# A change to a kernel

A Trainium2 kernel in raw Bass. Each change is traced through the code before it is run; then its result is given, and at the end why.

## The inputs

The reference program's inputs, by name, type and shape:

~~~text
x: float32 [32, 64, 256]
cond_64: float32 [32, 64]
mask_BxS_bf1: bool [32, 64]
L0_cond_g_norm: float32 [256]
L0_cond_Wq: float32 [256, 1024]
L0_cond_Wkv: float32 [256, 128]
L0_cond_q_scale: float32 [64]
L0_cond_k_scale: float32 [64]
L0_cond_null_attn_bias: float32 [16]
L0_cond_w0: float32 [1, 256]
L0_cond_b0: float32 [256]
L0_cond_g0: float32 [256]
L0_cond_w1: float32 [256, 256]
L0_cond_b1: float32 [256]
L0_cond_g1: float32 [256]
L0_cond_w2: float32 [256, 16]
L0_cond_b2: float32 [16]
L0_cond_Wout: float32 [1024, 256]
L0_cond_g_out: float32 [256]
L0_attn_Wq: float32 [256, 256]
L0_attn_Wk: float32 [256, 256]
L0_attn_Wv: float32 [256, 256]
L0_attn_Wo: float32 [256, 256]
L0_attn_decay_logit: float32 []
L0_attn_out_scale: float32 []
L0_cond2_wt: float32 [8, 256]
L0_cond2_wg: float32 [8, 64]
L0_cond2_w_gate: float32 [8, 256, 128]
L0_cond2_w_up: float32 [8, 256, 128]
L0_cond2_w_down: float32 [8, 128, 256]
L0_cond2_sw_gate: float32 [256, 256]
L0_cond2_sw_up: float32 [256, 256]
L0_cond2_sw_down: float32 [256, 256]
L0_ffn_W1: float32 [256, 1024]
L0_ffn_b1: float32 [1024]
L0_ffn_W2: float32 [1024, 256]
L0_ffn_b2: float32 [256]
~~~

## The kernel

This version passes the check below. Parts that the changes do not touch are left out, as marked.

~~~python
import concourse.bass as bass
from concourse import mybir
from contextlib import ExitStack
F32 = mybir.dt.float32
F32R = mybir.dt.float32r
U32 = mybir.dt.uint32
I32 = mybir.dt.int32
U8 = mybir.dt.uint8
ALU = mybir.AluOpType
ACT = mybir.ActivationFunctionType
AX_X = mybir.AxisListType.X
P = 128
B, S, D = (32, 64, 256)
T = B * S
NT = T // P
KD = D // P
H, DH = (16, 64)
HP = H // 2
NK = S + 1
QKV = H * DH + 2 * DH
NB3 = 3
QB = QKV // NB3
QH = QB // DH
PB = QH // 2
E, M = (8, 128)
# ... lines 26 to 31 left out
TG = GT // P
SB = GT // S
BATCHES = ((0, 8), (8, 8))
# ... lines 35 to 44 left out
BANK = 512
LATE = FB + E + B + KD * E
def adaln_attention_ffn(nc, a, out):
    ctx = ExitStack()
    with ctx:
        def sb(name, shape, dt=F32, scope=ctx):
            return scope.enter_context(nc.sbuf_tensor(name, shape, dt))
# ... lines 52 to 87 left out
        with ExitStack() as first:
            def s1(name, shape, dt=F32):
                return sb(name, shape, dt, first)
# ... lines 91 to 93 left out
            wout_h = s1('wout_h', [P, HP, D], F32R)
            wout_l = s1('wout_l', [P, HP, D], F32R)
# ... lines 96 to 100 left out
            bias = s1('bias', [P, H, NK])
            biasm = s1('biasm', [P, H, NK])
            mneg = s1('mneg', [P, NT, NK])
            decay = s1('decay', [P, P])
            colsc = s1('colsc', [P, 32])
            half = s1('half', [P, H + 1])
# ... lines 107 to 115 left out
            sq = s1('sq', [P, H + 1, DH])
            ss = s1('ss', [P, H + 1])
            sc = s1('sc', [P, H + 1])
            rn = s1('rn', [P, H + 1])
# ... lines 120 to 127 stand in the diff
            mx = s1('mx', [P, H])
            pe = s1('pe', [P, H, NK])
            den = s1('den', [P, H])
            rden = s1('rden', [P, H])
            pr = s1('pr', [P, H * S])
            zn = s1('zn', [P, 2, D])
            znT = s1('znT', [P, KD, P])
            uT = s1('uT', [P, KD, P])
# ... lines 136 to 139 left out
            with ExitStack() as early2:
# ... lines 141 to 146 left out
                w2p = s2('w2p', [P, KD, H])
                relT = s2('relT', [H, 2 * DH])
                goutr = s2('goutr', [P, D])
                nulls = s2('nulls', [P, 2 * DH + H])
                nkB, nullb, nvr = nulls[:, 0:DH], nulls[:, DH:DH + H], nulls[0:2, DH + H:2 * DH + H]
                nksq = s2('nksq', [P, DH])
                mask_u = s2('mask_u', [P, NT, S], U8)
                zeros = s2('zeros', [P, 2, 2, P])
            pT_h = s1('pT_h', [P, HP, P], F32R)
            pT_l = s1('pT_l', [P, HP, P], F32R)
            oT_h = s1('oT_h', [P, HP, P], F32R)
            oT_l = s1('oT_l', [P, HP, P], F32R)
# ... lines 159 to 180 left out
        with ExitStack() as routing:
            lg = sb('lg', [P, NT, E], scope=routing)
            score = sb('score', [P, NT, E], scope=routing)
# ... lines 184 to 215 left out
        bank = [ctx.enter_context(nc.psum_tensor(f'bank{i}', [P, BANK], F32)) for i in range(8)]
        xdram = nc.dram_tensor('slot_x', (ROWS, D), F32, kind='Internal')
        ydram = nc.dram_tensor('slot_y', (SLOTS * P, D), F32, kind='Internal')
        rel_dram = nc.dram_tensor('rel_scratch', (H, S, S), F32, kind='Internal')
        sems = {}
        for n in '''ld_x0 ld_x1 ld_x2 ld_rows ld_qkv ld_q2 ld_out ld_att ld_mlp ld_cols ld_mask ld_late st_rel ld_bias ld_u ld_f st_out
                    pc vc p_const p_tables p_ln    v_zero v_null  v_ln v_hn
                    v_rawqkv v_lower v_fold   v_decay  v_lin
# ... lines 224 to 230 stand in the diff
                    ohs rank_t pos tab st_zero st_x ld_xq0 ld_xq1 ld_xq2 ld_xq3 st_y0 st_y1 ld_g0 ld_g1 ld_g2 ld_g3
                    bx_t bxh bxl bgu_t bg ba bh bht_t bhh bhl bdn_t by
# ... lines 233 to 235 left out
        def upto(name):
            counted[name] = counted.get(name, 0) + 1
            return counted[name]
        def due(count):
            return max(count, 0) if isinstance(count, int) else count
        def settle(e):
            e.memset(carrier[:, :], 0.0)
        GN, GO, KSC, QSC, DLG, OSC, NKC, NVC, G0, G1, B2C, NSS, NRN, KQS, LNV, LNR, GOS, NKK, NX, MXN, ABX, EXA, LNA, LND, EX1 = (0, 2, 4, 5, 6, 7, 8, 9, 10, 12, 14, 15, 16, 17, 18, 19, 20, 22, 23, 24, 25, 26, 27, 28, 29)
# ... lines 244 to 250 stand in the diff
        SPLIT0 = 0
        def at_step(mapping, i):
            if isinstance(i, int) and i in mapping:
                mapping[i]()
        def pipeline(e, body, after={}):
# ... lines 256 to 265 left out
        def batch_of(g):
            return [b for b, (t0, n) in enumerate(BATCHES) if t0 <= g * TG < t0 + n][0]
        def batch_bank(b):
            return bank[1 if b % 2 == 0 else 0]
        def x_parts(g, k):
            h, l = (x1A_h, x1A_l) if g < 2 else (x1B_h, x1B_l)
            at_g = slice(g % 2 * GT, (g % 2 + 1) * GT)
# ... lines 273 to 281 left out
        def split_passes(e, dst, stat, mov, start, stop, **kw):
            e.matmul(dst, stat[0], mov[0], start=start, stop=False, **kw)
            e.matmul(dst, stat[0], mov[1], start=False, stop=False, **kw)
            return e.matmul(dst, stat[1], mov[0], start=False, stop=stop, **kw)
# ... lines 286 to 292 left out
        def _(e):
# ... lines 294 to 299 left out
            e.dma_start(colsc[:, 0:B2C + 1], a['cols']).then_inc(sems['ld_cols'], 16)
            e.dma_start(nulls[:, :], a['nulls'].to_broadcast([P, 2 * DH + H])).then_inc(sems['ld_cols'], 16)
            e.dma_start(raw_qkv[:, :, H * DH:QKV], kp('c_Wkv')).then_inc(sems['ld_qkv'], 16)
            e.dma_start(raw_qkv[:, :, 2 * QB:H * DH], kp('c_Wq')[:, :, 2 * QB:H * DH]).then_inc(sems['ld_qkv'], 16)
            e.dma_start(raw_qkv[:, :, 0:2 * QB], kp('c_Wq')[:, :, 0:2 * QB]).then_inc(sems['ld_q2'], 16)
# ... lines 305 to 315 left out
            for b in range(2):
                e.dma_start(bias[b * S:(b + 1) * S, :, 0:S], rel_dram.ap().rearrange('h i j -> i h j')).then_inc(sems['ld_bias'], 16)
# ... lines 318 to 335 left out
            with e.Fori(0, ZPARTS) as x:
                e.wait_ge(sems['unit'], due(x + NS))
                load_unit(gate_e, up_e, down_e, bass.ds(x, 1))
                e.dma_start(zero_v[bass.ds(x, 1), :, :, :].rearrange('c p q d -> p (c q) d'), zrow[:, :].rearrange('p (o d) -> p o d', o=1).to_broadcast([P, ROWS // P // ZPARTS, D])).then_inc(sems['st_zero'], 16)
# ... lines 340 to 374 left out
        def _(e):
            def diagonal(t, pattern, base, cm):
                return e.affine_select(out=t, in_=t, compare_op=ALU.not_equal, fill=1.0, base=base, pattern=pattern, channel_multiplier=cm)
            e.memset(half[:, :], -0.5).then_inc(sems['pc'], 1)
            e.wait_ge(sems['pc'], upto('pc'))
            e.memset(posrow[:, :], 1.0).then_inc(sems['pc'], 1)
            e.wait_ge(sems['pc'], upto('pc'))
            e.iota(posrow[0:1, 0:DH], pattern=[[-1, DH]], base=S - 1, channel_multiplier=0, allow_small_or_imprecise_dtypes=True).then_inc(sems['pc'], 1)
            e.wait_ge(sems['pc'], upto('pc'))
            e.memset(ident[:, :], 0.0).then_inc(sems['pc'], 1)
            e.wait_ge(sems['pc'], upto('pc'))
            diagonal(ident[:, :], [[-1, P]], 0, 1).then_inc(sems['pc'], 1)
            e.wait_ge(sems['pc'], upto('pc'))
            def position_norm(n):
                e.wait_ge(sems['v_ln'], due(n + 1))
                e.tensor_tensor(col(LNR, DH), col(LNV, DH), half[0:DH, 0:1], ALU.pow).then_inc(sems['p_ln'], 1)
                e.wait_ge(sems['p_ln'], upto('p_ln'))
            def constants():
                e.memset(zeros[:, :, :, :], 0.0).then_inc(sems['pc'], 1)
                e.wait_ge(sems['pc'], upto('pc'))
                before = mneg[:, 0:2, 0:S]
                e.memset(before, 1.0).then_inc(sems['pc'], 1)
                e.wait_ge(sems['pc'], upto('pc'))
                e.tensor_copy(ones[:, :].rearrange('p (a b) -> p a b', b=S), before).then_inc(sems['pc'], 1)
                e.wait_ge(sems['pc'], upto('pc'))
                e.affine_select(out=before, in_=before, compare_op=ALU.is_gt, fill=0.0, base=0, pattern=[[S, 2], [1, S]], channel_multiplier=-1).then_inc(sems['pc'], 1)
# ... lines 401 to 408 stand in the diff
                e.wait_ge(sems['pc'], upto('pc'))
            def late_constants():
                e.wait_ge(sems['ld_mask'], 16 * 1)
                e.tensor_scalar(mneg[:, :, 0:S], mask_u[:, :, :], -1.0, BIG, ALU.add, ALU.mult).then_inc(sems['pc'], 1)
                e.wait_ge(sems['pc'], upto('pc'))
                e.memset(zrow[:, :], 0.0).then_inc(sems['pc'], 1)
                e.wait_ge(sems['pc'], upto('pc'))
                e.memset(cg[:, :, :, :], 0.0).then_inc(sems['pc'], 1)
                e.wait_ge(sems['pc'], upto('pc'))
                e.memset(pair_of[:, :], 0.0).then_inc(sems['pc'], 1)
                e.wait_ge(sems['pc'], upto('pc'))
                diagonal(pair_of[:, :].rearrange('p (a b) -> p a b', b=S), [[-1, 2], [0, S]], 0, 1).then_inc(sems['pc'], 1)
                e.wait_ge(sems['pc'], upto('pc'))
                e.iota(iota_j[:, :], pattern=[[1, SLOTS]], base=0, channel_multiplier=0, allow_small_or_imprecise_dtypes=True).then_inc(sems['pc'], 1)
                e.wait_ge(sems['pc'], upto('pc'))
                for n in range(WORD):
                    e.memset(powers[:, :].rearrange('p (w n) -> p w n', n=WORD)[:, :, n:n + 1], float(E ** n)).then_inc(sems['pc'], 1)
                    e.wait_ge(sems['pc'], upto('pc'))
                for b in range(NB):
                    e.memset(rmask[b][:, :, :], 1.0).then_inc(sems['pc'], 1)
                    e.wait_ge(sems['pc'], upto('pc'))
                    e.memset(rmask[b][:, :, 0:1], 0.0).then_inc(sems['pc'], 1)
                    e.wait_ge(sems['pc'], upto('pc'))
                e.iota(decay[:, :], pattern=[[-1, P]], base=-1, channel_multiplier=1, allow_small_or_imprecise_dtypes=True).then_inc(sems['pc'], 1)
                e.wait_ge(sems['pc'], upto('pc'))
                e.iota(iota_e[:, :], pattern=[[1, E]], base=0, channel_multiplier=0, allow_small_or_imprecise_dtypes=True).then_inc(sems['p_const'], 1)
                e.wait_ge(sems['p_const'], upto('p_const'))
            def after_norm0():
# ... lines 437 to 439 left out
                e.tensor_tensor(col(NRN), col(NSS), half[:, 0:1], ALU.pow).then_inc(sems['p_tables'], 1)
# ... lines 441 to 453 stand in the diff
            def first_bias():
# ... lines 455 to 457 left out
            def after_first_scores():
# ... lines 459 to 461 left out
                e.wait_ge(sems['v_rawqkv'], due(NB3))
            def mask_decay():
                e.wait_ge(sems['a_decay'], 3)
                e.affine_select(out=decay[:, :], in_=decay[:, :], compare_op=ALU.is_gt, fill=0.0, base=0, pattern=[[-1, P]], channel_multiplier=1).then_inc(sems['pc'], 1)
                e.wait_ge(sems['pc'], upto('pc'))
                e.memset(decay[S:P, 0:S], 0.0).then_inc(sems['p_tables'], 1)
                e.wait_ge(sems['p_tables'], upto('p_tables'))
            def after_second_scores():
                e.wait_ge(sems['v_lower'], 1)
            def mask_bias(i):
                e.wait_ge(sems['sim'], due(NB3 * i))
                e.tensor_tensor(biasm[:, :, :], bias[:, :, :], (mneg[:, i:i + 1, :] if isinstance(i, int) else mneg[:, bass.ds(i, 1), :]).to_broadcast([P, H, NK]), ALU.add).then_inc(sems['biasm'], 1)
            def split_unit(u):
                e.wait_ge(sems['unit_h'], due(u + 1))
                e.tensor_tensor(at_tile(wu_l, u), stage[:, :], at_tile(wu_h, u).bitcast(F32), ALU.subtract).then_inc(sems['unit'], 1)
# ... lines 477 to 494 stand in the diff
                    e.wait_ge(sems['pT_t'], due(2 * (i - 1)))
                    e.tensor_tensor(pr[:, :].rearrange('p (h k) -> p h k', h=H), pe[:, :, 0:S], rden[:, :].rearrange('p (h o) -> p h o', o=1).to_broadcast([P, H, S]), ALU.mult).then_inc(sems['pr'], 1)
# ... lines 497 to 502 left out
                if live(0):
                    e.wait_ge(sems['mx'], due(i + 1))
                    e.tensor_tensor(sim[:, :, :], sim[:, :, :], mx[:, :].rearrange('p (h o) -> p h o', o=1).to_broadcast([P, H, NK]), ALU.subtract).then_inc(sems['simc'], 1)
# ... lines 506 to 512 stand in the diff
                    e.wait_ge(sems['xn'], due(i + 2))
# ... lines 514 to 518 left out
            for b, (t0, n) in enumerate(BATCHES):
# ... lines 520 to 539 left out
        def _(e):
# ... lines 541 to 550 left out
            def qkv_upper(c):
                for k in range(KD):
                    last = e.activation(wqkv_h[:, k, c * QB:(c + 1) * QB], raw_qkv[:, k, c * QB:(c + 1) * QB], ACT.Copy, scale=col(GN + k))
# ... lines 554 to 562 left out
            def wout_upper():
                e.wait_ge(sems['ld_out'], 16 * 1)
                e.activation(wout_h[:, :, :], raw_out[:, :, :], ACT.Copy).then_inc(sems['a_wouth'], 1)
                e.wait_ge(sems['a_wouth'], upto('a_wouth'))
            def wvo_upper():
                e.wait_ge(sems['v_fold'], 2 + KD)
                e.activation(wvo_h[:, :, :], wvo_f[:, :, :], ACT.Copy).then_inc(sems['a_tables'], 1)
                e.wait_ge(sems['a_tables'], upto('a_tables'))
            before_squares = {-1: before_first_squares, 0: wvo_upper, NT: lambda: x_upper(1)}
            def decay_exp():
                e.wait_ge(sems['v_decay'], 1)
                e.activation(col(EXA), col(ABX), ACT.Exp, scale=-1.0).then_inc(sems['a_decay'], 1)
                e.wait_ge(sems['a_decay'], upto('a_decay'))
            def decay_log():
                e.wait_ge(sems['v_decay'], 2)
                e.activation(col(LNA), col(EX1), ACT.Ln).then_inc(sems['a_decay'], 1)
                e.wait_ge(sems['a_decay'], upto('a_decay'))
            def decay_power():
                e.wait_ge(sems['v_decay'], 3)
                e.activation(decay[:, :], decay[:, :], ACT.Exp, scale=col(LND)).then_inc(sems['a_decay'], 1)
                e.wait_ge(sems['a_decay'], upto('a_decay'))
            def wt_upper():
                e.wait_ge(sems['ld_late'], 16 * 2)
                e.activation(wt_h[:, :, :], wt_raw[:, :, :], ACT.Copy).then_inc(sems['a_tables'], 1)
# ... lines 587 to 593 stand in the diff
                if live(1):
                    e.wait_ge(sems['xnT'], due(i + 2))
                    e.wait_ge(sems['qkv'], due(NB3 * (i + 1)))
                    e.activation(xnT_h[:, :, :], bank[0][:, 0:D].rearrange('p (k t) -> p k t', k=KD), ACT.Copy).then_inc(sems['xnT_h'], 1)
                if live(-3):
                    e.wait_ge(sems['rt_t'], due(i - 2))
                    e.wait_ge(sems['vo_t'], due(i - 3))
                    e.activation(rT_h[:, :, :], bank[7][:, 0:D].rearrange('p (k t) -> p k t', k=KD), ACT.Copy).then_inc(sems['rT_h'], 1)
                if live(-1):
                    e.wait_ge(sems['av_t'], due(2 * (i - 1)))
                    for c in range(2):
                        e.wait_ge(sems['pT_t'], due(2 * (i - 1) + c + 1))
                        e.activation(pT_h[:, 4 * c:4 * c + 4, :], bank[4 + c][:, :].rearrange('p (b t) -> p b t', b=4), ACT.Copy).then_inc(sems['pT_h'], 1)
                def z_copy():
                    e.wait_ge(sems['znT_t'], due(i - 1))
                    e.wait_ge(sems['sc_t'], due(i - 2))
# ... lines 610 to 616 stand in the diff
                        e.activation(sq[:, QH * c:QH * c + n, :], bank[1 + c][:, 0:n * DH].rearrange('p (h d) -> p h d', d=DH), ACT.Square).then_inc(sems['sq'], 1)
                        if m == 1 and live(-2):
# ... lines 619 to 621 left out
                if live(-1):
                    e.wait_ge(sems['wo_t'], due(i - 1))
                    for b in range(2):
                        e.wait_ge(sems['av_t'], due(2 * (i - 1) + b + 1))
                        e.activation(oT_h[:, :, b * S:(b + 1) * S], bank[6 + b][:, :].rearrange('p (c t) -> p c t', c=HP), ACT.Identity, bias=col(NVC)).then_inc(sems['oT_h'], 1)
                if live(0):
                    e.wait_ge(sems['simc'], due(i + 1))
                    e.wait_ge(sems['pr'], due(i))
                    e.activation(pe[:, :, :], sim[:, :, :], ACT.Exp).then_inc(sems['pe'], 1)
                if live(1):
                    e.wait_ge(sems['av_t'], due(2 * i))
                    e.wait_ge(sems['qkv'], due(NB3 * (i + 2)))
# ... lines 634 to 639 stand in the diff
                if part is not None and part[1] == 0:
                    u = part[0]
                    e.wait_ge(sems['ld_u'], 48 * (u + 1))
                    e.activation(at_tile(wu_h, u), stage[:, :], ACT.Copy).then_inc(sems['unit_h'], 1)
            def split_dense(c):
                e.wait_ge(sems['ld_f'], 16 * (2 if c < KD else 4))
                dst = w1_h[:, c, :] if c < KD else w2_h[:, (c - KD) * 4:(c - KD) * 4 + 4, :].rearrange('p k n -> p (k n)')
                e.activation(dst, fstage[:, c % 2, :], ACT.Copy).then_inc(sems['f_h'], 1)
            def x_upper(g):
                for k in range(KD):
                    e.wait_ge(sems['x1T_t'], due(KD * g + k + 1))
                    e.activation(x_parts(g, k)[0], bank[2 + k][:, :], ACT.Copy).then_inc(sems['x1T_h'], 1)
            def router_exp(b):
                t0, n = BATCHES[b]
                e.wait_ge(sems['lgs'], due(b + 1))
                e.activation(le[:, t0:t0 + n, :], lg[:, t0:t0 + n, :], ACT.Exp, scale=0.5).then_inc(sems['ra'], 1)
            def first_x():
                e.wait_ge(sems['lg_t'], 1)
                e.activation(cg[:, :, 0, :], bank[1][0:2, 0:NT * E].rearrange('p (t e) -> p t e', e=E), ACT.Copy).then_inc(sems['cg'], 1)
# ... lines 659 to 661 left out
            def unit_gate(n):
                e.wait_ge(sems['gate_t'], due(n + 1))
                e.wait_ge(sems['lk'], due(n))
                e.activation(gs[:, :], gate_bank(n)[:, :], ACT.Copy, scale=0.01).then_inc(sems['gs'], 1)
            def unit_upper(n):
# ... lines 667 to 669 left out
                e.activation(hh[:, n % 2, :], hw[:, n % 2, :], ACT.Copy).then_inc(sems['hh'], 1)
            def shared_out(g):
                e.wait_ge(sems['down_t'], due(NS * (g + 1)))
                for c in range(2):
                    e.activation(p_all[:, g * TG + 2 * c:g * TG + 2 * c + 2, :], bank[2 + c][:, :].rearrange('p (t n) -> p t n', t=2), ACT.Copy).then_inc(sems['p'], 1)
# ... lines 675 to 691 left out
            def slot_x(s):
                e.wait_ge(sems['bx_t'], due(s + 1))
                e.wait_ge(sems['bgu_t'], due(s - 1))
                e.activation(bxT_h[:, s % 2, :, :, :].rearrange('p t k m -> p (t k m)'), bank[s % 2][:, :], ACT.Copy).then_inc(sems['bxh'], 1)
            def slot_leak(s):
                e.wait_ge(sems['bgu_t'], due(s + 1))
                e.wait_ge(sems['ba'], due(s))
                e.activation(bg[:, :, :], bank[2 + s % 2][:, :].rearrange('p (t h m) -> p t h m', t=2, h=2)[:, :, 0, :], ACT.Copy, scale=0.01).then_inc(sems['bg'], 1)
            def slot_h(s):
                e.wait_ge(sems['bht_t'], due(s + 1))
                e.wait_ge(sems['bdn_t'], due(s - 1))
                e.activation(bhT_h[:, s % 2, :, :], bank[4 + s % 2][:, 0:2 * P].rearrange('p (t m) -> p t m', t=2), ACT.Copy).then_inc(sems['bhh'], 1)
            def slot_y(s):
                e.wait_ge(sems['bdn_t'], due(s + 1))
                e.wait_ge(sems[f'st_y{s % 2}'], 16 * (s // 2))
                e.activation(yb[:, s % 2, :, :], bank[6 + s % 2][:, :].rearrange('p (t n) -> p t n', t=2), ACT.Copy).then_inc(sems['by'], 1)
            e.activation(b2hl[:, :], b2r[:, :], ACT.Copy).then_inc(sems['b2_h'], 1)
# ... lines 709 to 726 left out
            def y_upper(g):
                for k in range(KD):
                    e.wait_ge(sems['yT_t'], due(KD * g + k + 1))
                    e.wait_ge(sems['f1_t'], due(FB * g))
                    e.activation(yT_h[:, k, :], bank[k][:, :], ACT.Copy).then_inc(sems['yT_h'], 1)
# ... lines 732 to 746 left out
        def _(e):
            e.wait_ge(sems['pc'], 5)
# ... lines 749 to 762 left out
            def lower_qkv(c):
                e.wait_ge(sems['a_qkvh'], due(NB3 - c))
# ... lines 765 to 768 left out
            def after_first_stats():
                e.wait_ge(sems['ld_cols'], 16 * 2)
                e.tensor_scalar(col(KQS), col(KSC), col(QSC), 8.0, ALU.mult, ALU.mult).then_inc(sems['vc'], 1)
                e.wait_ge(sems['vc'], upto('vc'))
                e.tensor_scalar(col(NX), col(DLG), -1.0, None, ALU.mult).then_inc(sems['vc'], 1)
                e.wait_ge(sems['vc'], upto('vc'))
                e.tensor_tensor(col(ABX), col(NX), col(DLG), ALU.max).then_inc(sems['v_decay'], 1)
                e.wait_ge(sems['v_decay'], upto('v_decay'))
                position_scale(0)
            def after_first_xn():
# ... lines 779 to 784 left out
                e.scalar_tensor_tensor(nvhl[:, :], nvf[:, :], ident[0:2, 1:2], nvhl[:, :].bitcast(F32), ALU.mult, ALU.add).then_inc(sems['vc'], 1)
# ... lines 786 to 788 left out
                e.reduce_sum(col(NSS), nksq[:, :], AX_X).then_inc(sems['vc'], 1)
                e.wait_ge(sems['vc'], upto('vc'))
                e.tensor_scalar(col(NSS), col(NSS), 1e-24, None, ALU.max).then_inc(sems['v_null'], 1)
                e.wait_ge(sems['v_null'], upto('v_null'))
                e.wait_ge(sems['pc'], 6)
# ... lines 794 to 803 left out
            def bias_table():
                e.wait_ge(sems['t_mlp'], 3)
                e.tensor_scalar(relT[:, 0:DH], bank[7][0:H, 0:DH], col(B2C, H), None, ALU.add).then_inc(sems['v_lin'], 1)
                e.wait_ge(sems['v_lin'], upto('v_lin'))
                e.wait_ge(sems['p_tables'], 1)
                e.tensor_scalar(col(NKK), col(NKC), col(NRN), col(KQS), ALU.mult, ALU.mult).then_inc(sems['v_null'], 1)
                e.wait_ge(sems['v_null'], upto('v_null'))
            before_second_sums = {-1: bias_table}
            def fold_qk():
# ... lines 813 to 816 left out
                for k in range(KD):
                    e.scalar_tensor_tensor(mqk[:, k, :], bank[7][:, k * D:(k + 1) * D], col(GO + k), goutr[:, :], ALU.mult, ALU.mult).then_inc(sems['v_fold'], 1)
                    e.wait_ge(sems['v_fold'], upto('v_fold'))
            def decay_rate():
# ... lines 821 to 823 left out
                e.tensor_scalar(col(MXN), col(NX), 0.0, None, ALU.max).then_inc(sems['vc'], 1)
                e.wait_ge(sems['vc'], upto('vc'))
                e.wait_ge(sems['a_decay'], 2)
                e.tensor_tensor(col(LND), col(LNA), col(MXN), ALU.add).then_inc(sems['vc'], 1)
                e.wait_ge(sems['vc'], upto('vc'))
                e.tensor_scalar(col(LND), col(LND), -1.0, None, ALU.mult).then_inc(sems['v_decay'], 1)
# ... lines 830 to 834 left out
            def decay_sum():
                e.wait_ge(sems['a_decay'], 1)
                e.tensor_scalar(col(EX1), col(EXA), 1.0, None, ALU.add).then_inc(sems['v_decay'], 1)
                e.wait_ge(sems['v_decay'], upto('v_decay'))
            def decay_ready():
                e.wait_ge(sems['p_tables'], 3)
            before_retrieval = {0: lambda: [fold_vo(), wout_lower()], 3: decay_ready}
            def fold_vo():
                for k in range(KD):
                    e.tensor_tensor(col(GOS + k), col(GO + k), col(OSC), ALU.mult).then_inc(sems['vc'], 1)
                    e.wait_ge(sems['vc'], upto('vc'))
                e.wait_ge(sems['t_fold'], 3)
                e.tensor_scalar(wvo_f[:, 0, :], bank[6][:, 0:D], col(GOS), None, ALU.mult).then_inc(sems['vc'], 1)
                e.wait_ge(sems['vc'], upto('vc'))
                e.tensor_scalar(wvo_f[:, 1, :], bank[6][:, D:2 * D], col(GOS + 1), None, ALU.mult).then_inc(sems['v_fold'], 1)
# ... lines 850 to 861 left out
            def layer_norm_stats(src, n, t, m, ve_ready, ve, rs_taken):
# ... lines 863 to 865 left out
                e.bn_aggr(mv[:, n, :], st6[:, n, :]).then_inc(sems[m], 1)
                e.wait_ge(sems[m], due(2 * t + 2))
# ... lines 868 to 877 stand in the diff
                    e.tensor_scalar(xn[:, :], at_tile(xs, i + 1), mv[:, 0, 0:1], rs1[:, 0:1], ALU.subtract, ALU.mult).then_inc(sems['xn'], 1)
                at_step(after_xn, i)
                if live(0):
                    e.wait_ge(sems['v_h'], due(i + 1))
                    for b, r in ((0, 0), (0, 1), (1, 0), (1, 1)):
                        at_b = (slice(r * DH, (r + 1) * DH), par, b, slice(r * DH, (r + 1) * DH))
                        last = e.tensor_tensor(vblk_l[at_b], bank[NB3][b * S:(b + 1) * S, QB - DH:QB], vblk_h[at_b].bitcast(F32), ALU.subtract)
                    last.then_inc(sems['vblk'], 1)
# ... lines 886 to 892 left out
                if live(-3):
                    e.wait_ge(sems['sc_t'], due(i - 2))
                    e.wait_ge(sems['rt_t'], due(i - 3))
                    e.scalar_tensor_tensor(at[:, :], bank[7][:, 0:P], D ** (-0.5), decay[:, :], ALU.mult, ALU.mult).then_inc(sems['at'], 1)
# ... lines 897 to 906 stand in the diff
                    e.tensor_scalar(zn[:, par, :], bank[6][:, 0:D], mv[:, 1, 0:1], rs2[:, 0:1], ALU.subtract, ALU.mult).then_inc(sems['zn'], 1)
                if live(0):
                    e.wait_ge(sems['sim'], due(NB3 * (i + 1)))
                    e.reduce_max(mx[:, :], sim[:, :, :], AX_X).then_inc(sems['mx'], 1)
# ... lines 911 to 914 left out
                if live(-1):
                    for c in range(2):
                        e.wait_ge(sems['pT_h'], due(2 * (i - 1) + c + 1))
# ... lines 918 to 927 stand in the diff
                    sums(0)
# ... lines 929 to 932 left out
                    layer_norm_stats(at_tile(xs, i + 2), 0, i + 2, 'mv1', 'ln1_ve', ve1, 'ln1_rs')
# ... lines 934 to 939 stand in the diff
                        e.scalar_tensor_tensor(oT_l[:, :, b * S:(b + 1) * S], bank[6 + b][:, :].rearrange('p (c t) -> p c t', c=HP), col(NVC), oT_h[:, :, b * S:(b + 1) * S].bitcast(F32), ALU.add, ALU.subtract).then_inc(sems['oT_l'], 1)
                if live(0):
                    e.wait_ge(sems['pe'], due(i + 1))
                    e.reduce_sum(den[:, :], pe[:, :, :], AX_X).then_inc(sems['den'], 1)
                    e.wait_ge(sems['den'], due(i + 1))
                    e.wait_ge(sems['pr'], due(i))
                    e.reciprocal(rden[:, :], den[:, :]).then_inc(sems['rden'], 1)
                if live(-3):
                    e.wait_ge(sems['vo_t'], due(i - 2))
# ... lines 949 to 963 stand in the diff
                pick = lambda w1, w2: w1[:, c, :] if c < KD else w2[:, (c - KD) * 4:(c - KD) * 4 + 4, :].rearrange('p k n -> p (k n)')
# ... lines 965 to 972 left out
            def over_experts(t, n):
                return t.rearrange('p (t o) -> p t o', o=1).to_broadcast([P, n, E])
# ... lines 975 to 977 left out
            def router_logits(b):
                t0, n = BATCHES[b]
                ts = slice(t0, t0 + n)
# ... lines 981 to 984 left out
            def router_top(b):
                t0, n = BATCHES[b]
                ts = slice(t0, t0 + n)
# ... lines 988 to 990 left out
                rlink(e.tensor_tensor(score[:, ts, :], le[:, ts, :], over_experts(lrec[:, ts], n), ALU.mult))
                settle(e)
                for t in range(t0, t0 + n):
                    last = e.max(top[:, t, :], score[:, t, :])
                rlink(last)
                settle(e)
                for t in range(t0, t0 + n):
                    last = e.max_index(topi[:, t, :], top[:, t, :], score[:, t, :])
# ... lines 999 to 1005 left out
                e.tensor_tensor_scan(cs[b][:, :, :].rearrange(flat), rmask[b][:, :, :].rearrange(flat), ohs[b][:, :, :].bitcast(F32).rearrange(flat), 0.0, ALU.mult, ALU.add).then_inc(sems['ohs'], 1)
# ... lines 1007 to 1118 left out
            def mix_first(g, t):
# ... lines 1120 to 1122 left out
                e.scalar_tensor_tensor(yg[:, g % 2, 0, t, :], yg[:, g % 2, 0, t, :], topw[:, i, 0:1], p_all[:, i, :], ALU.mult, ALU.add).then_inc(sems['ym'], 1)
            def mix_second(g, t):
                i = g * TG + t
                e.wait_ge(sems['ym'], due(i + 1))
                e.scalar_tensor_tensor(yg[:, g % 2, 0, t, :], yg[:, g % 2, 1, t, :], topw[:, i, 1:2], yg[:, g % 2, 0, t, :], ALU.mult, ALU.add).then_inc(sems['yv'], 1)
# ... lines 1128 to 1135 left out
            for g in range(G):
# ... lines 1137 to 1145 left out
                for c in range(2):
                    i = g * TG + 2 * c
                    e.wait_ge(sems['f2_c'], due(2 * g + c + 1))
                    e.tensor_tensor(p_all[:, i:i + 2, :], bank[6 + c][:, :].rearrange('p (t n) -> p t n', t=2), xs[:, i:i + 2, :], ALU.add).then_inc(sems['obuf'], 1)
        @block.tensor
        def _(e):
            e.wait_ge(sems['pc'], 5)
# ... lines 1153 to 1176 left out
                    e.wait_ge(sems['pc'], 8)
# ... lines 1178 to 1183 left out
            def after_first_projection():
# ... lines 1185 to 1199 left out
                e.wait_ge(sems['p_tables'], 2)
# ... lines 1201 to 1204 left out
            def body(i, par, live, part):
                if live(-2):
                    e.wait_ge(sems['oT_h'], due(2 * (i - 1)))
                    e.wait_ge(sems['oT_l'], due(2 * (i - 1) - 1))
                    for c in range(HP):
                        upper_passes(e, bank[6][:, 0:D], (wout_h[:, c, :], wout_l[:, c, :]), oT_h[:, c, :], c == 0)
                    e.wait_ge(sems['oT_l'], due(2 * (i - 1)))
                    for c in range(HP):
                        last = e.matmul(bank[6][:, 0:D], oT_l[:, c, :], wout_h[:, c, :], start=False, stop=c == HP - 1)
                    last.then_inc(sems['wo_t'], 1)
                if live(0):
                    e.wait_ge(sems['kn2'], due(i + 1))
                    e.wait_ge(sems['znT'], due(i - 2))
                    e.transpose(bank[0][:, 0:P], kn2[:, :, :].rearrange('p a d -> p (a d)'), ident[:, :]).then_inc(sems['kT_t'], 1)
                    e.wait_ge(sems['x1'], due(i - 3))
                    e.wait_ge(sems['uT'], due(i - 2))
                    for c in (1, 0):
                        e.wait_ge(sems['qn'], due(NB3 * i + (NB3, 2)[c]))
                        for j in range(4):
                            h = 8 * c + 2 * j
                            last = e.transpose(bank[4 + c][:, j * P:(j + 1) * P], qn[:, h:h + 2, :].rearrange('p h d -> p (h d)'), ident[:, :])
# ... lines 1226 to 1232 stand in the diff
                at_step(after_xnT, i)
                if live(-3):
                    e.wait_ge(sems['uT'], due(i - 2))
                    e.wait_ge(sems['oT_l'], due(2 * (i - 1) if live(-2) else 2 * NT))
                    for k in range(KD):
# ... lines 1238 to 1252 stand in the diff
                        last = e.matmul(bank[7][:, k * P:(k + 1) * P], zn[:, 1 - par, k * P:(k + 1) * P], at[:, :], start=True, stop=True)
                    last.then_inc(sems['rt_t'], 1)
                at_step(while_retrieving, i)
                if live(-1):
                    e.wait_ge(sems['pr'], due(i))
                    e.wait_ge(sems['qT'], due(2 * (i + 1) if live(0) else 2 * NT))
                    e.wait_ge(sems['xnT_l'], due(i + 2 if live(1) else NT))
                    for c in range(2):
                        for j in range(4):
                            h = 8 * c + 2 * j
                            last = e.transpose(bank[4 + c][:, j * P:(j + 1) * P], pr[:, h * S:(h + 2) * S], ident[:, :])
# ... lines 1264 to 1268 left out
                        last = e.transpose(bank[0][:, k * P:(k + 1) * P], zn[:, par, k * P:(k + 1) * P], ident[:, :])
                    last.then_inc(sems['znT_t'], 1)
                if live(1):
                    e.wait_ge(sems['xnT_l'], due(i + 2))
                    for m, c in enumerate(BANKS3):
                        e.wait_ge(sems['sim'], due(NB3 * i + m + 1))
                        at_step(before_bank[m], i)
                        for k in range(KD):
                            last = split_passes(e, bank[1 + c][:, 0:QB], (xnT_h[:, k, :], xnT_l[:, k, :]), (wqkv_h[:, k, c * QB:(c + 1) * QB], wqkv_l[:, k, c * QB:(c + 1) * QB]), k == 0, k == KD - 1)
                        if c == NB3 - 1:
                            last = e.matmul(bank[NB3][:, QB - DH:QB], ones[0:2, :], nvhl[:, :], start=False, stop=True, skip_group_check=True)
# ... lines 1280 to 1285 left out
                if live(-1):
                    e.wait_ge(sems['pT_l'], due(2 * i))
                    e.wait_ge(sems['vblk'], due(i))
                    e.wait_ge(sems['zn'], due(i - 1))
                    e.wait_ge(sems['rT_l'], due(i - 2))
                    for b in range(2):
                        last = split_passes(e, bank[6 + b][:, :], (vblk_h[:, 1 - par, b, :], vblk_l[:, 1 - par, b, :]), (pT_h[:, :, b * S:(b + 1) * S], pT_l[:, :, b * S:(b + 1) * S]), True, True)
# ... lines 1293 to 1299 left out
                if live(-2):
                    e.wait_ge(sems['znT'], due(i - 1))
                    e.wait_ge(sems['pT_l'], due(2 * i if live(-1) else 2 * NT))
                    for j in range(KD):
                        for k in range(KD):
                            last = e.matmul(bank[5][:, j * P:(j + 1) * P], mqk[:, k, j * P:(j + 1) * P], znT[:, k, :], start=k == 0, stop=k == KD - 1)
# ... lines 1306 to 1312 left out
            def logits(g):
# ... lines 1314 to 1316 left out
                lo = (g * TG - BATCHES[b][0]) * 2 * E
                e.matmul(batch_bank(b)[:, lo:lo + TG * 2 * E], pair_of[:, :], cg[:, g * TG:(g + 1) * TG, :, :], start=True, stop=False, skip_group_check=True)
                for t in range(TG):
                    dst = batch_bank(b)[:, lo + t * 2 * E:lo + (t + 1) * 2 * E]
# ... lines 1321 to 1325 left out
            def ranks(b):
                n = BATCHES[b][1]
                e.wait_ge(sems['ohs'], due(b + 1))
                dst = batch_bank(b)[:, BANK // 2:BANK // 2 + n * E].rearrange('p (e t) -> p e t', t=n)
# ... lines 1330 to 1332 left out
                e.matmul(dst, ones[:, :], cs[b][:, :, 0:n], start=False, stop=True, skip_group_check=True).then_inc(sems['rank_t'], 1)
# ... lines 1334 to 1348 left out
            def down(n):
# ... lines 1350 to 1353 left out
                for t in range(TG):
                    dst = bank[2 + t // 2][:, t % 2 * D:(t % 2 + 1) * D]
# ... lines 1356 to 1359 left out
            def first_x():
                e.wait_ge(sems['sim'], due(NB3 * NT))
# ... lines 1362 to 1413 left out
            def slot_gate_up(s):
                e.wait_ge(sems['bxl'], due(s + 1))
                e.wait_ge(sems['bh'], due(s - 1))
                for t in range(2):
                    u = slot_unit(2 * s + t)
                    dst = bank[2 + s % 2][:, t * D:(t + 1) * D]
# ... lines 1420 to 1543 left out
~~~

## The check

Each version is built for the chip and then run in the instruction-level simulator with its race detector on. The run must end, and the outputs must be finite and agree with the reference within bounds. A version can fail by a data race, a semaphore race, a deadlock, NaN or inf, wrong values, a read of memory that it has not written, or a refusal by the build. The simulator fills memory that was never written with NaN and refuses most reads of bytes that still belong to an earlier tile.

## Change 1, to the kernel above

~~~diff
--- before.py
+++ after.py
@@ -120,8 +120,7 @@
             qn = s1('qn', [P, H, DH])
             kn2 = s1('kn2', [P, 2, DH])
             qT = s1('qT', [P, HP, P])
-            kT = s1('kT', [P, P])
-            kblk = s1('kblk', [P, 2, 2 * NK])
+            kh = s1('kh', [P, 2, NK])
             vblk_h = s1('vblk_h', [P, 2, 2, P], F32R)
             vblk_l = s1('vblk_l', [P, 2, 2, P], F32R)
             sim = s1('sim', [P, H, NK])
@@ -224,7 +223,7 @@
                     a_sil a_qkvh a_wouth  a_decay   a_tables
                     t_hT t_mlp t_fold    unit_h unit
                     mv1 ln1_ve ln1_rs xn xnT xnT_h xnT_l qkv sq ss ss_c rn qn kn2 v_h
-                    kT_t kT kblk vblk qT_t qT sim_t biasm sim mx simc pe den rden pr
+                    kT_t kh vblk qT_t qT sim_t biasm sim mx simc pe den rden pr
                     pT_t pT_h pT_l av_t oT_h oT_l wo_t mv2 ln2_ve ln2_rs zn
                     znT_t znT uT_t uT sc_t at rt_t rT_h rT_l vo_t x1
                     f_h f_l b2_h b2_hl x1T_t x1T_h x1T_l f2_c cg lg_t lgs ra
@@ -244,7 +243,15 @@
         def col(c, n=P):
             return colsc[0:n, c:c + 1]
         BANKS3 = tuple(reversed(range(NB3)))
-        NORM_PARTS = ((2 * QH, H + 1), (0, 2 * QH))
+        NORM_PARTS = ((2 * QH, H + 1), (QH, 2 * QH), (0, QH))
+        LAST_PAIR = HP - 1
+        def score_place(r, c):
+            return (bank[3], r * NK) if c == LAST_PAIR else (bank[2 - r], c * NK)
+        def score_part(t, m):
+            return t[:, 2 * LAST_PAIR:H, :] if m == 0 else t[:, m - 1:2 * LAST_PAIR:2, :]
+        def score_bank(m):
+            n = (2, LAST_PAIR, LAST_PAIR)[m]
+            return bank[3 - m][:, 0:n * NK].rearrange('p (h k) -> p h k', k=NK)
         FIRST_I, LAST_I = (-2, NT + 2)
         STEADY0, STEADY1 = (4, NT - 3)
         PAIRS = (STEADY1 - STEADY0 + 1) // 2
@@ -401,8 +408,6 @@
                 e.wait_ge(sems['pc'], upto('pc'))
                 e.tensor_copy(strict[:, :].rearrange('p (a b) -> p a b', b=S), before).then_inc(sems['pc'], 1)
                 e.wait_ge(sems['pc'], upto('pc'))
-                e.memset(kblk[:, :, :], 0.0).then_inc(sems['pc'], 1)
-                e.wait_ge(sems['pc'], upto('pc'))
                 e.memset(relT[:, :], -BIG).then_inc(sems['pc'], 1)
                 e.wait_ge(sems['pc'], upto('pc'))
                 e.memset(mneg[:, :, S:NK], 0.0).then_inc(sems['pc'], 1)
@@ -441,13 +446,10 @@
                 e.wait_ge(sems['p_tables'], upto('p_tables'))
                 late_constants()
             def after_first_projection():
-                e.wait_ge(sems['rn'], 2)
+                e.wait_ge(sems['rn'], NB3)
                 e.wait_ge(sems['ln1_rs'], 2)
                 e.wait_ge(sems['v_null'], 2)
-                for r in range(2):
-                    for b in range(2):
-                        last = e.tensor_copy(kblk[r * DH:(r + 1) * DH, b, r * NK + S:r * NK + S + 1], colsc[r * DH:(r + 1) * DH, NKK:NKK + 1])
-                last.then_inc(sems['p_tables'], 1)
+                e.tensor_copy(kh[:, :, S], colsc[:, NKK:NKK + 1].to_broadcast([P, 2])).then_inc(sems['p_tables'], 1)
                 e.wait_ge(sems['p_tables'], upto('p_tables'))
                 e.tensor_copy(bias[:, :, S:NK], nullb.rearrange('p (h o) -> p h o', o=1)).then_inc(sems['pc'], 1)
                 e.wait_ge(sems['pc'], upto('pc'))
@@ -477,18 +479,11 @@
             position_norm(0)
             def body(i, par, live, part):
                 if live(0):
-                    e.wait_ge(sems['kT'], due(i + 1))
-                    e.wait_ge(sems['sim_t'], due(NB3 * i))
-                    e.wait_ge(sems['rn'], due(2 * (i + 1)))
+                    e.wait_ge(sems['rn'], due(NB3 * (i + 1)))
                     e.wait_ge(sems['ln1_rs'], due(i + 2 if live(1) else NT))
                     if not (isinstance(i, int) and i == 0):
                         e.wait_ge(sems['biasm'], due(i + 1))
                     e.wait_ge(sems['pr'], due(i - 1))
-                    for r in range(2):
-                        head = slice(r * DH, (r + 1) * DH)
-                        last = e.tensor_tensor(kblk[head, :, r * NK:r * NK + S], kT[head, :].rearrange('p (b s) -> p b s', b=2), colsc[head, KQS:KQS + 1].rearrange('p (o s) -> p o s', o=1).to_broadcast([DH, 2, S]), ALU.mult)
-                    last.then_inc(sems['kblk'], 1)
-                    e.wait_ge(sems['kblk'], due(i + 1))
                 at_step(after_keys, i)
                 if live(-1):
                     e.wait_ge(sems['rden'], due(i))
@@ -506,7 +501,7 @@
                 if live(1):
                     e.wait_ge(sems['qn'], due(NB3 * (i + 1)))
                     for n, (lo, hi) in enumerate(NORM_PARTS):
-                        e.wait_ge(sems['ss_c'], due(2 * (i + 1) + n + 1))
+                        e.wait_ge(sems['ss_c'], due(NB3 * (i + 1) + n + 1))
                         e.tensor_tensor(rn[:, lo:hi], sc[:, lo:hi], half[:, lo:hi], ALU.pow).then_inc(sems['rn'], 1)
                 if live(2):
                     e.wait_ge(sems['ln1_ve'], due(i + 3))
@@ -587,7 +582,8 @@
                 e.wait_ge(sems['a_tables'], upto('a_tables'))
             def body(i, par, live, part):
                 if live(0):
-                    e.wait_ge(sems['sim_t'], due(NB3 * i))
+                    e.wait_ge(sems['kT_t'], due(i + 1))
+                    e.activation(kh[:, :, 0:S], bank[0][:, 0:P].rearrange('p (b s) -> p b s', b=2), ACT.Copy, scale=col(KQS)).then_inc(sems['kh'], 1)
                     for n, c in enumerate((1, 0)):
                         e.wait_ge(sems['qT_t'], due(2 * i + n + 1))
                         e.activation(qT[:, 4 * c:4 * c + 4, :], bank[4 + c][:, :].rearrange('p (b t) -> p b t', b=4), ACT.Copy).then_inc(sems['qT'], 1)
@@ -610,7 +606,7 @@
                     e.activation(znT[:, :, :], bank[0][:, 0:D].rearrange('p (k t) -> p k t', k=KD), ACT.Copy).then_inc(sems['znT'], 1)
                 at_step(before_squares, i)
                 if live(1):
-                    e.wait_ge(sems['ss'], due(2 * (i + 1)))
+                    e.wait_ge(sems['ss'], due(NB3 * (i + 1)))
                     for m, c in enumerate(BANKS3):
                         e.wait_ge(sems['qkv'], due(NB3 * (i + 1) + m + 1))
                         n = min(QH, H + 1 - QH * c)
@@ -634,6 +630,9 @@
                     for b, r in ((0, 0), (0, 1), (1, 0), (1, 1)):
                         last = e.activation(vblk_h[r * DH:(r + 1) * DH, 1 - par, b, r * DH:(r + 1) * DH], bank[NB3][b * S:(b + 1) * S, QB - DH:QB], ACT.Copy)
                     last.then_inc(sems['v_h'], 1)
+                    e.wait_ge(sems['rn'], due(NB3 * (i + 1) + 1))
+                    e.wait_ge(sems['kT_t'], due(i + 1))
+                    e.activation(kn2[:, :, :], bank[NB3][:, QB - 2 * DH:QB - DH].rearrange('p (o d) -> p o d', o=1).to_broadcast([P, 2, DH]), ACT.Copy, scale=rn[:, H:H + 1]).then_inc(sems['kn2'], 1)
                 if live(-2):
                     e.wait_ge(sems['uT_t'], due(i - 1))
                     e.activation(uT[:, :, :], bank[5][:, 0:D].rearrange('p (k t) -> p k t', k=KD), ACT.Copy).then_inc(sems['uT'], 1)
@@ -868,10 +867,6 @@
                 e.wait_ge(sems[rs_taken], due(t))
                 e.tensor_scalar(ve[:, :], mv[:, n, 1:2], EPS, None, ALU.add).then_inc(sems[ve_ready], 1)
             def body(i, par, live, part):
-                if live(0):
-                    e.wait_ge(sems['kT_t'], due(i + 1))
-                    e.wait_ge(sems['kblk'], due(i))
-                    e.tensor_copy(kT[:, :], bank[0][:, 0:P]).then_inc(sems['kT'], 1)
                 if live(1):
                     e.wait_ge(sems['ln1_rs'], due(i + 2))
                     e.wait_ge(sems['xnT'], due(i + 1))
@@ -897,10 +892,9 @@
                 if live(0):
                     e.wait_ge(sems['biasm'], due(i + 1))
                     e.wait_ge(sems['pe'], due(i))
-                    for m, c in enumerate(BANKS3):
-                        n = min(QH, H - QH * c)
+                    for m in range(NB3):
                         e.wait_ge(sems['sim_t'], due(NB3 * i + m + 1))
-                        e.tensor_tensor(sim[:, QH * c:QH * c + n, :], bank[1 + c][:, 0:n * NK].rearrange('p (h k) -> p h k', k=NK), biasm[:, QH * c:QH * c + n, :], ALU.add).then_inc(sems['sim'], 1)
+                        e.tensor_tensor(score_part(sim, m), score_bank(m), score_part(biasm, m), ALU.add).then_inc(sems['sim'], 1)
                 if live(-2):
                     e.wait_ge(sems['ln2_rs'], due(i - 1))
                     e.wait_ge(sems['rt_t'], due(i - 3))
@@ -918,10 +912,10 @@
                         e.tensor_tensor(pT_l[:, 4 * c:4 * c + 4, :], bank[4 + c][:, :].rearrange('p (b t) -> p b t', b=4), pT_h[:, 4 * c:4 * c + 4, :].bitcast(F32), ALU.subtract).then_inc(sems['pT_l'], 1)
                 def sums(n):
                     lo, hi = NORM_PARTS[n]
-                    e.wait_ge(sems['sq'], due(NB3 * (i + 1) + (1, NB3)[n]))
+                    e.wait_ge(sems['sq'], due(NB3 * (i + 1) + n + 1))
                     e.reduce_sum(ss[:, lo:hi], sq[:, lo:hi, :], AX_X).then_inc(sems['ss'], 1)
-                    e.wait_ge(sems['ss'], due(2 * (i + 1) + n + 1))
-                    e.wait_ge(sems['rn'], due(2 * (i + 1)))
+                    e.wait_ge(sems['ss'], due(NB3 * (i + 1) + n + 1))
+                    e.wait_ge(sems['rn'], due(NB3 * (i + 1)))
                     e.tensor_scalar(sc[:, lo:hi], ss[:, lo:hi], 1e-24, None, ALU.max).then_inc(sems['ss_c'], 1)
                 at_step(before_sums, i)
                 if live(1):
@@ -934,6 +928,7 @@
                 at_step(before_second_sums, i)
                 if live(1):
                     sums(1)
+                    sums(2)
                 if live(-1):
                     for b in range(2):
                         e.wait_ge(sems['oT_h'], due(2 * (i - 1) + b + 1))
@@ -949,15 +944,11 @@
                     e.tensor_tensor(at_tile(xs, i - 3), bank[4][:, 0:D], at_tile(xs, i - 3), ALU.add).then_inc(sems['x1'], 1)
                 at_step(before_norms, i)
                 if live(1):
-                    e.wait_ge(sems['rn'], due(2 * (i + 1) + 1))
-                    e.wait_ge(sems['kT_t'], due(i + 1))
-                    e.wait_ge(sems['v_h'], due(i + 2))
-                    e.tensor_scalar(kn2[:, :, :], bank[NB3][:, QB - 2 * DH:QB - DH].rearrange('p (o d) -> p o d', o=1).to_broadcast([P, 2, DH]), rn[:, H:H + 1], None, ALU.mult).then_inc(sems['kn2'], 1)
+                    e.wait_ge(sems['kn2'], due(i + 2))
                     e.wait_ge(sems['qT_t'], due(2 * (i + 1)))
-                    for c in BANKS3:
+                    for m, c in enumerate(BANKS3):
                         n = min(QH, H - QH * c)
-                        if c < NB3 - 1:
-                            e.wait_ge(sems['rn'], due(2 * (i + 2)))
+                        e.wait_ge(sems['rn'], due(NB3 * (i + 1) + m + 1))
                         e.tensor_tensor(qn[:, QH * c:QH * c + n, :], bank[1 + c][:, 0:n * DH].rearrange('p (h d) -> p h d', d=DH), rn[:, QH * c:QH * c + n].rearrange('p (h o) -> p h o', o=1).to_broadcast([P, n, DH]), ALU.mult).then_inc(sems['qn'], 1)
             def split_dense(c):
                 e.wait_ge(sems['f_h'], due(c + 1))
@@ -1226,7 +1217,7 @@
                         last.then_inc(sems['qT_t'], 1)
                 if live(1):
                     e.wait_ge(sems['xn'], due(i + 2))
-                    e.wait_ge(sems['kT'], due(i + 1))
+                    e.wait_ge(sems['kh'], due(i + 1))
                     for k in range(KD):
                         last = e.transpose(bank[0][:, k * P:(k + 1) * P], xn[:, k * P:(k + 1) * P], ident[:, :])
                     last.then_inc(sems['xnT'], 1)
@@ -1238,15 +1229,28 @@
                         last = e.matmul(bank[7][:, 0:P], znT[:, k, :], uT[:, k, :], start=k == 0, stop=k == KD - 1)
                     last.then_inc(sems['sc_t'], 1)
                 if live(0):
-                    e.wait_ge(sems['kblk'], due(i + 1))
+                    e.wait_ge(sems['p_tables'], 2)
+                    e.wait_ge(sems['kh'], due(i + 1))
                     e.wait_ge(sems['vblk'], due(i + 1))
-                    for c in reversed(range(HP)):
-                        if c % 4 == 3:
-                            e.wait_ge(sems['qT'], due(2 * i + (1 if c > 4 else 2)))
+                    e.wait_ge(sems['qT'], due(2 * i + 1))
+                    def score(r, c):
+                        dst, lo = score_place(r, c)
+                        head = slice(r * DH, (r + 1) * DH)
                         for b in range(2):
-                            last = e.matmul(bank[1 + c // PB][b * S:(b + 1) * S, c % PB * 2 * NK:(c % PB + 1) * 2 * NK], qT[:, c, b * S:(b + 1) * S], kblk[:, b, :], start=True, stop=True)
-                        if c % PB == 0:
-                            last.then_inc(sems['sim_t'], 1)
+                            last = e.matmul(dst[b * S:(b + 1) * S, lo:lo + NK], qT[head, c, b * S:(b + 1) * S], kh[head, b, :], start=True, stop=True)
+                        return last
+                    score(0, LAST_PAIR)
+                    score(1, LAST_PAIR - 1)
+                    score(0, LAST_PAIR - 1)
+                    score(1, LAST_PAIR).then_inc(sems['sim_t'], 1)
+                    for c in reversed(range(LAST_PAIR - 1)):
+                        if c == 3:
+                            e.wait_ge(sems['p_tables'], 2)
+                            e.wait_ge(sems['qT'], due(2 * i + 2))
+                        for r in range(2):
+                            last = score(r, c)
+                            if c == 0:
+                                last.then_inc(sems['sim_t'], 1)
                 if live(-3):
                     e.wait_ge(sems['at'], due(i - 2))
                     for k in range(KD):
~~~

### Trace

1. Hunks in order.
- Buffers: `kT`, `kblk` go; `kh [P,2,NK]` comes. Semaphores `kT`, `kblk` become `kh`.
- `NORM_PARTS` has three parts; `score_place`, `score_part`, `score_bank` lay out banks 1 to 3.
- Pool: the `kblk` memset (one `pc` count) goes; the null column is copied into `kh[:, :, S]`; the key scaling block goes; `rn` counts by 3.
- ACT: drops the `sim_t` wait, adds the `kh` copy from bank 0 and the `kn2` copy from bank 3; `sq` waits on `ss` by 3.
- DVE: `kT` copy and `kn2` go; the sim add uses new views; `sums` runs three times; `qn` waits per part.
- PE: `xnT` waits on `kh`; scores are 64-row matmuls.

2. Score layout. H=16, HP=8, NK=65, so LAST_PAIR=7. Pairs 0 to 6 use `bank[2 - r]` at c*65, ending at 455 of 512 columns. Pair 7 uses bank 3 at 0 and 65. `score_bank(0)` is bank 3 with 2 heads, matching `t[:, 14:16, :]`. `score_bank(1)` is bank 2 with 7 heads, matching 0:14:2 (r=0). `score_bank(2)` is bank 1 with 1:14:2 (r=1). All 16 heads are covered once, in the right places; `biasm` takes the same view. The sum has one PSUM input and one SBUF input, which DVE allows.

3. Score counts. `score(1, LAST_PAIR)` increments `sim_t` to 3i+1 with bank 3 finished. The loop runs c=5..0; at c=0, r=0 gives 3i+2 (bank 2 finished), r=1 gives 3i+3 (bank 1). DVE reads banks 3, 2, 1 at those counts. The next projection waits `sim` 3i+m+1 for banks 3, 2, 1, the same order. The Trainium skill's TensorE page says matmuls complete in program order, so one increment covers the earlier ones.

4. Do different row tiles write one bank together? Pairs 0 to 6 keep r=0 in bank 2 and r=1 in bank 1. Bank 3 takes both row tiles: score(0,7), score(1,6), score(0,6), score(1,7). The PSUM page of the Trainium skill warns that two row tiles in one bank and quadrant collide. Between the two bank 3 writers stands score(0,6), which uses the same row and column tiles as score(0,7), and score(1,6) does likewise ahead of score(1,7). score(0,6) needs score(0,7) through its tiles, and matmuls start in order, so score(1,7) begins behind it. The overlap is avoided on the array; this is the tightest access. b=0 and b=1 are different column tiles on disjoint partitions, which may share a bank.

5. Operands. `qT[head, c, ...]` is [64,64] and `kh[head, b, :]` is [64,65], both starting at partition 0 or 64; outputs start at 0 or 64. K=64 contracts one head, and `kn2` holds the key twice so both halves of `kh` carry it. Each matmul has start=True, so stale bits do not matter.

6. Are banks 1 and 2 free when score(1,6) and score(0,6) write? PE waited `qn` 3i+3 for the c=0 transposes earlier in its queue, so DVE has read all three banks; the squares came before `rn`, hence before `qn`. V in bank 3 is guarded by `vblk` i+1. Only pairs 4 to 7 are used until c==3, where `qT` 2i+2 is waited. Closed.

7. `kh` writers. Columns 0:S come from ACT, announced by `kh` i+1, on which PE waits. Column S comes from Pool, announced as `p_tables` 2: after_norm0 gives 1, this copy 2, mask_decay 3. PE waits `p_tables` 2 before the first score. `colsc[:, NKK]` is ready by `v_null` 2. The two writers touch disjoint bytes, and together they leave no column unwritten.

8. With ACT's `sim_t` wait gone, may `kh` be overwritten while scores i-1 read it? ACT waits `kT_t` i+1, whose transpose follows scores i-1 in PE order and completes after them. `qT` is covered by `qT_t`. Scale `col(KQS)` is settled on DVE through `vc` before the `ss_c` that leads via `rn` and `kn2` to `kT_t`. Bank 0 is reused by `xnT` only after `kh` i+1.

9. `kn2` on ACT. It follows the `v_h` copy and its wait `qkv` 3(i+2), so bank 3 is written. It waits `rn` 3(i+1)+1, the part 12:17 that contains column H=16. It waits `kT_t` i+1, the previous read of `kn2`. Could DVE read bank 3 at once? `qn` waits `kn2` i+2 first, and `vblk_l` follows `qn` on DVE. Could Pool rewrite `rn[:, H]` too soon? Pool waits `qn` 3(i+1), which followed `kn2` i+1. An activation with a pointer scale on Copy already exists in `qkv_upper`.

10. Norm counts. At i=-1: `sq` 1,2,3 for heads 12:17, 6:12, 0:6; `sums(n)` waits n+1; `ss`, `ss_c`, `rn` go 1,2,3. At i=5 the base is 18 and the waits are 19,20,21. The `qn` order is banks 3,2,1 with parts m=0,1,2. Pool's `after_first_projection` waits `rn` 3, its own full first round. Every printed use moved from 2 to 3.

11. What did DVE's removed `kT_t` wait also guard? `vblk_l[par]` was last read by the av product of tile i-2. `v_h` i+1 came after ACT's `av_t` 2(i-1), which covers it. `xn`, `qn`, `at`, `zn` have their own printed waits. On Pool the removed waits guarded `kblk` only; `biasm` keeps `sim`.

12. `pc` shift. Counts 1 to 10 stand before the removed memset; printed waits are 5, 6 and 8 (zeros is 6, ones is 8). Later memsets come one count lower. Any wait above 10 in left-out lines cannot be judged.

13. Cycle? ACT's `kn2` needs `rn` part 0, which needs Pool past `simc`, and DVE's `sums(0)`. `sums(0)` needs `sq`, earlier on ACT, and `rn` of the round before; `simc` needs `mx`, which needs `sim`, which needs scores from this step's `kh` and `qT`, also earlier on ACT. At i=-1 `bias_table` stands after `sums(0)`. Work on ACT behind `kn2` (`uT`) is not needed by any of these. The setup steps at i=-1 are partly left out; no printed edge closes a loop.

14. Space falls: 512 and 1040 bytes go per partition, 520 come.

15. No fault follows from the printed lines. The riskiest access is bank 3 from two row tiles, closed by the score(1,6), score(0,6) pair between; next are left-out setup counts. The forecast is a pass.

Verdict before the run: it passes the check (chance of passing: 75 in 100).

### Result

The version failed with a data race.

~~~text
PsumBankConflict: PSUM bank conflict (core 0): PE WRITE(bank3) and the earlier PE WRITE(bank3) both use PSUM bank 3, partitions 0-31, and nothing orders them: the earlier instruction is PE instruction #55 and engine PE is only synchronized with PE instructions through #48. PSUM collision: two Tensor Engine matmuls from different row tiles (stationary operands at SBUF partitions 0 and 64, tiling mode 64x64) write the same PSUM bank quadrant (partitions 0-63 and 0-63) without ordering. The PE array runs different row tiles of one tiling mode concurrently; on trn2 this is NRT error 1004 (PSUM_COLLISION) at 4 or more fp32 columns per matmul and silently wrong sums at 1-2 columns.
Prior Instruction I-3999 :  PE Matmult wait:S[s_qT]>=1 out=[dt.float32@bank3_set:[[512, 64], [1, 65]]] in=[dt.float32@kh_set:[[130, 64], [1, 65]], dt.float32@qT_set+896:[[1024, 64], [1, 64]]] start_tensor_calc=True stop_tensor_calc=True tile_size=(64, 64) tile_position=(0, 0) 
Current Instruction I-4005 :  PE Matmult out=[dt.float32@bank3_set+65:[[512, 64], [1, 65]]] in=[dt.float32@kh_set+8320:[[130, 64], [1, 65]], dt.float32@qT_set+66432:[[1024, 64], [1, 64]]] start_tensor_calc=True stop_tensor_calc=True tile_size=(64, 64) tile_position=(64, 0) 
  Fil
~~~

## Trying a fix

The message names two matmuls of tile i=0. I-3999 (PE #55, wait `qT`>=1, row tile 0, bank 3 offset 0) is the first of `score(0, LAST_PAIR)`. Six matmuls later I-4005 (row tile 64, offset 65, `kh` +8320 = 64*130) is the first of `score(1, LAST_PAIR)`. The new `score_place` sends both to `bank[3]`, on the same partitions, and PE is synchronized only through #48. Step 4 took the score pair between them for an order, but queue order does not order different row tiles. Eight heads need 8*65 = 520 columns, over 512, so a row tile cannot keep one bank. The repair can supply a completed wait: `score(0, LAST_PAIR)` signals, PE waits before `score(1, LAST_PAIR)`. Pairs 0 to 6 keep separate banks. The message's end is cut.

~~~diff
--- before.py
+++ after.py
@@ -224,5 +224,5 @@
                     t_hT t_mlp t_fold    unit_h unit
                     mv1 ln1_ve ln1_rs xn xnT xnT_h xnT_l qkv sq ss ss_c rn qn kn2 v_h
-                    kT_t kh vblk qT_t qT sim_t biasm sim mx simc pe den rden pr
+                    kT_t kh vblk qT_t qT sim_r sim_t biasm sim mx simc pe den rden pr
                     pT_t pT_h pT_l av_t oT_h oT_l wo_t mv2 ln2_ve ln2_rs zn
                     znT_t znT uT_t uT sc_t at rt_t rT_h rT_l vo_t x1
@@ -1240,7 +1240,8 @@
                             last = e.matmul(dst[b * S:(b + 1) * S, lo:lo + NK], qT[head, c, b * S:(b + 1) * S], kh[head, b, :], start=True, stop=True)
                         return last
-                    score(0, LAST_PAIR)
+                    score(0, LAST_PAIR).then_inc(sems['sim_r'], 1)
                     score(1, LAST_PAIR - 1)
                     score(0, LAST_PAIR - 1)
+                    e.wait_ge(sems['sim_r'], due(i + 1))
                     score(1, LAST_PAIR).then_inc(sems['sim_t'], 1)
                     for c in reversed(range(LAST_PAIR - 1)):
~~~

Each tile raises `sim_r` once, on the second matmul of `score(0, LAST_PAIR)`, and PE waits for i+1 before the other row tile enters bank 3. The increment stands ahead of the wait in the same queue, so no cycle arises. The change removed two semaphore names and added one; `sim_r` restores the old total. The main risk is a later fault that this one hid, likely in the moved `kn2` or left-out setup waits. Chance of passing: 82 in 100.

The patched version passed the check.

The run confirms the cause: with the completion wait on `sim_r` the check passes, and no second fault shows; the patched version was not run on a chip. The patch cures the fault and keeps the new score layout. It gives up the overlap of the two row tiles in bank 3, as PE holds `score(1, LAST_PAIR)`, and the matmuls behind it in the queue, until `score(0, LAST_PAIR)` has finished. The printed lines show no other place to mend.

## Why change 1 failed

The deciding rule is in the message and in the PSUM page that step 4 cites: different row tiles may not write one bank and quadrant at the same time, and software must synchronise them. Disjoint columns do not help.

Before the change each score matmul took `qT[:, c, ...]` and `kblk[:, b, :]` over all 128 rows, so the scores had no second row tile.

On a chip overlapping writes of 65 columns would raise error 1004, by that page. Whether the four matmuls between the two calls let these two overlap was not run.

The trace in hindsight. Step 4 found the right pair and cited the right warning, then closed it with "score(0,6) needs score(0,7) through its tiles, and matmuls start in order, so score(1,7) begins behind it. The overlap is avoided on the array". It assumed that reuse of a tile by a later matmul proves that the earlier one has finished writing. The TensorE page of the Trainium skill says the drain of one matmul overlaps the fill of the next, and matmuls of different row tiles run concurrently; program order of starts and ends is not a wait between their writes.

The printed change showed it: from `score(0, LAST_PAIR)` to `score(1, LAST_PAIR)` there is no `wait_ge`, and `sim_t` is raised only on the second. The patched version puts a wait there.

Step 15 repeated the false closure. Steps 2, 10 and 14 hold.

To carry over. Where matmuls use different row tiles of one tiling mode, list the banks and quadrants that more than one of these row tiles writes, and require that a wait on completion, direct or through other waits, or an explicit drain orders each such pair of writes; matmuls issued between them are neither.
